# A change to a kernel

A Trainium2 kernel in raw Bass for eight cores. Each change is traced through the code before it is run; then its result is given, and at the end why.

## The inputs

From the reference program:

~~~python
kernel_name = 'mk_adaln_d1_jaxref_2048_dc5f6f'
~~~

The reference program's inputs, by name, type and shape, before any split over the cores:

~~~text
L0_attn_x: float32 [1, 8192, 2048]
L0_attn_Wq: float32 [2048, 2048]
L0_attn_Wk: float32 [2048, 2048]
L0_attn_Wv: float32 [2048, 2048]
L0_attn_Wo: float32 [2048, 2048]
L0_attn_bo: float32 [2048]
L0_attn_lq1: float32 [64]
L0_attn_lq2: float32 [64]
L0_attn_lk1: float32 [64]
L0_attn_lk2: float32 [64]
L0_ffn_w_gate: float32 [8192, 2048]
L0_ffn_w_up: float32 [8192, 2048]
L0_ffn_w_down: float32 [2048, 8192]
L0_c: float32 [1, 2048]
L0_wmod: float32 [2048, 12288]
~~~

## The kernel

This version passes the check below. Parts that the changes do not touch are left out, as marked.

~~~python
import numpy as np
import concourse.bass as bass
import concourse.mybir as mybir
from concourse.bass_utils import run_bass_kernel_spmd
F32 = mybir.dt.float32
BF16 = mybir.dt.bfloat16
I16 = mybir.dt.int16
FP8 = mybir.dt.float8e4
ALU = mybir.AluOpType
AF = mybir.ActivationFunctionType
AX = mybir.AxisListType
NCORE = 8
DIM = 2048
TOKC = 1024
NH = 16
D = 64
TWOH = 32
DI = 8192
LAM_INIT = 0.8 - 0.6 * float(np.exp(-0.3 * 12))
SCALE = D ** (-0.5)
EPS = 1e-5
QB = 128.0
C_FW = float(np.float32(1.0 / np.sqrt(DI)))
def _perm_qk():
    p = np.zeros(DIM, dtype=np.int64)
    for i in range(TWOH):
        pp, h = i // 16, i % 16
        for d in range(D):
            p[i * D + d] = h * 128 + 2 * d + pp
    return p
def _hadamard(n):
    h = np.array([[1.0]], dtype=np.float32)
    while h.shape[0] < n:
        h = np.block([[h, h], [h, -h]])
    return np.ascontiguousarray(h.astype(np.float32))
def build_program():
    nc = bass.Bass("TRN2", target_bir_lowering=False)
    def din(name, shape, dt=F32):
        return nc.dram_tensor(name, list(shape), dt, kind="ExternalInput").ap()
# ... lines 40 to 46 left out
    y = nc.dram_tensor("y", [DIM, TOKC], F32, kind="ExternalOutput").ap()
    x2scr = nc.dram_tensor("x2scr", [DIM, TOKC], F32, kind="Internal").ap()
    qscr = nc.dram_tensor("qscr", [DIM, TOKC], F32, kind="Internal").ap()
    kscr = nc.dram_tensor("kscr", [DIM, TOKC], F32, kind="Internal").ap()
    vscr = nc.dram_tensor("vscr", [TOKC, DIM], F32, kind="Internal").ap()
    tD = nc.dram_tensor("tD", [16 * 128, 8192], FP8, kind="Internal").ap()
    uscr = nc.dram_tensor("uscr", [4 * 128, 16384], F32, kind="Internal").ap()
    def sball(name, shape, dt=F32):
        return nc.sbuf_tensor(name, list(shape), dt).__enter__()
    AR = sball("AR", [128, 51968])
    CST = sball("CST", [128, 552])
# ... lines 58 to 70 left out
    PS = nc.psum_tensor("PS", [128, 4096], F32).__enter__()
    pbk = [PS[:, i * 512:(i + 1) * 512] for i in range(8)]
    def sem(name):
        return nc.semaphore(name).__enter__()
    KB = 256
    def arena(kb, cols):
        return AR[:, int(kb * KB):int(kb * KB) + cols]
    HHI = arena(0, 8192).bitcast(BF16)
    HLO = arena(32, 8192).bitcast(BF16)
    X = arena(64, 16384)
    NRING = 4
    def ring(n):
        return arena(128 + 8 * (n % NRING), 2048)
    def wbase(w):
        return 168 + 8 * (w % 4) if w < 48 else (112, 120, 96, 104)[w % 4]
    def whi(w):
        return arena(wbase(w), 1024).bitcast(BF16)
    def wlo(w):
        return arena(wbase(w) + 4, 1024).bitcast(BF16)
    PACC = arena(168, 2048)
    CROW = arena(176, 2048)[0:1, :]
    PROWA = arena(184, 1024)
    PROWB = arena(188, 1024)
    PSQ = [arena(192, 1024), arena(196, 1024)]
    GACC = [arena(64, 2048), arena(72, 2048), arena(80, 2048), arena(88, 2048)]
    def qkev(s):
        return arena(96 + 4 * (s % 3), 1024)
    Q2 = arena(64, 4096)
    K2 = arena(80, 4096)
    def vev(b):
        return arena(96 + 2 * (b % 3), 512)
    def ebuf(j):
        return arena(102 + 2 * (j % 4), 512)
    SHB = arena(110, 256)
    DBUF = arena(111, 256)
    DT = arena(112, 4096)
    AHI = arena(0, 8192).bitcast(BF16)
    ALO = arena(32, 8192).bitcast(BF16)
    def bdg(gr):
        return arena(64 + 8 * (gr % 2), 2048)
    def vgr(gr):
        return arena(80 + 8 * (gr % 2), 2048)
    def outs(j):
        return arena(102 + 2 * (j % 4), 512)
    def sqj(j):
        return arena(96 + 2 * (j % 3), 512)
    X2H = [arena(64, 8192), arena(168, 8192)]
    SACC = arena(160, 1024)
    QACC = arena(164, 1024)
    WSQ = arena(200, 512)
    BGATE = lamt[:, 32:48]
    WOU = [(fo, h) for fo in range(14) for h in range(2)]
    WOU += [(14, 0), (15, 0), (14, 1), (15, 1)]
    def x2c(fo, h):
        return X2H[h][:, fo * 512:(fo + 1) * 512]
    ROWA = [arena(112, 512), arena(16, 512)]
    ROWB = [arena(114, 512), arena(18, 512)]
    FTM = [arena(116, 512), arena(20, 512)]
    FACC = [arena(118, 1024), arena(22, 1024)]
    FDG = [arena(122, 512), arena(26, 512)]
    FM = [arena(124, 512), arena(28, 512)]
    SBC = [arena(126, 512), arena(200, 512)]
# ... lines 133 to 189 left out
    GVEC = [1, 0, 2, 3, 4, 5]
    ring_order = [("G", i) for i in range(32)] + [("W", 0), ("W", 1)]
    nm, ng = 0, 32
    WO_M = [3] * 12 + [2] * 2 + [0, 0]
    QK_T = [4] * 16 + [5] * 16
    QK_G = [3] * 8 + [2] * 20 + [0] * 4
# ... lines 196 to 209 left out
    for fo in range(16):
# ... lines 211 to 216 left out
    QK_SPILL = {pos[("W", s + 4)] + 1: s for s in range(30)}
    def ring_src(kind, i):
        if kind == "W":
            return wP[i * 128:(i + 1) * 128, :]
        if kind == "G":
            r = GVEC[i // 16] * 16 + i % 16
            return wmP[r * 128:(r + 1) * 128, :]
        src = (wgP, wuP, wdP)[i // 64]
        return src[(i % 64) * 128:(i % 64 + 1) * 128, :]
    def ring_wait(e, kind, i):
        n = pos[(kind, i)]
        e.wait_ge(ring_ld[n % NRING], 16 * (n // NRING + 1))
    def ring_slot(kind, i):
        return ring(pos[(kind, i)])
# ... lines 231 to 237 left out
        def qk_spill(s):
            dst = qscr if s < 16 else kscr
            fc = s % 16
            q.wait_ge(projev_done, 2 * s + 2)
            q.dma_start(out=dst[fc * 128:(fc + 1) * 128, :],
                        in_=qkev(s)).then_inc(qks_done[s % 3], 16)
        def v_spill(b):
            c, tp = b // 4, b % 4
            q.wait_ge(vev_done, b + 1)
            q.dma_start(
                out=vscr[tp * 256:(tp + 1) * 256, c * 256:(c + 1) * 256].rearrange(
                    "(b t) e -> t b e", t=128),
                in_=vev(b).rearrange("p (b e) -> p b e", b=2)).then_inc(vs_done[b % 3], 16)
        def qk_load(i):
            for j, (dst, src) in enumerate(((Q2, qscr), (K2, kscr))):
                for par in range(2):
                    t0 = i * 256 + par * 128
                    q.dma_start(
                        out=dst[64 * par:64 * par + 64, :].rearrange("p (i t) -> p i t", t=128),
                        in_=src.rearrange("(i d) t -> d i t", d=64)[:, :, t0:t0 + 128]
                    ).then_inc(qk_ld[2 * j + par], 16)
        def vg_load(gr):
            q.dma_start(
                out=vgr(gr).rearrange("p (g e) -> p g e", e=128),
                in_=vscr.rearrange("t (j e) -> (t j) e", e=128)[
                    gr * 2048:(gr + 1) * 2048, :].rearrange("(g p) e -> p g e", p=128)
            ).then_inc(vg_ld[gr % 2], 16)
        def xr_load(h, p):
            q.dma_start(
                out=X2H[h][:, p * 2048:(p + 1) * 2048].rearrange("p (c t) -> p c t", t=512),
                in_=xT[p * 512:(p + 1) * 512, h * 512:(h + 1) * 512].rearrange(
                    "(c p) t -> p c t", p=128)).then_inc(xr_ld[h][p], 16)
        def x2_spill(h, p, units):
            q.wait_ge(x2_done, units)
            q.dma_start(
                out=x2scr[p * 512:(p + 1) * 512, h * 512:(h + 1) * 512].rearrange(
                    "(c p) t -> p c t", p=128),
                in_=X2H[h][:, p * 2048:(p + 1) * 2048].rearrange("p (c t) -> p c t", t=512)
            ).then_inc(x2s_done[h][p], 16)
# ... lines 277 to 371 left out
        def mean(m):
            ring_wait(s_, "M", m)
            sl = ring_slot("M", m)
            s_.activation(sl, sl, AF.Abs, accum_out=redp[:, m:m + 1]).then_inc(mean_done, 1)
        def qk_evict(s, half):
            n = 2 * s + half
            s_.wait_ge(proj_done, n + 1)
            if s == 0:
                s_.wait_ge(hlo_done, 16)
            if half == 0 and s >= 3:
                s_.wait_ge(qks_done[s % 3], 16 * (s // 3))
            s_.activation(qkev(s)[:, half * 512:(half + 1) * 512], pbk[n % 4],
                          AF.Copy).then_inc(projev_done, 1)
        def v_evict(b):
            s_.wait_ge(v_done, b + 1)
            if b >= 3:
                s_.wait_ge(vs_done[b % 3], 16 * (b // 3))
            elif b == 0:
                for d in range(3):
                    s_.wait_ge(qks_done[d], 16 * (11 if d < 2 else 10))
            s_.activation(vev(b), pbk[b % 4], AF.Copy).then_inc(vev_done, 1)
        def sm_exp(i, hb):
            s_.wait_ge(smsub_done, 4 * i + 2 * hb + 2)
            for par in range(2):
                j = 4 * i + 2 * par + hb
                s_.activation(ebuf(j), ebuf(j), AF.Exp, scale=SCALE).then_inc(smexp_done, 1)
# ... lines 398 to 439 left out
        def a_hi(j):
            s_.wait_ge(tr_done, j + 1)
            s_.activation(
                AHI.rearrange("p (a t) -> p a t", t=1024)[:, :, j * 32:(j + 1) * 32],
                pbk[4 + j % 4].rearrange("p (t a) -> p a t", a=16),
                AF.Copy).then_inc(ahi_done, 1)
        def rms_root(j):
            rr = rmst[:, 80 + (j % 4) * 4:84 + (j % 4) * 4]
            s_.wait_ge(rms_rcp, j + 1)
            s_.activation(rr, rr, AF.Sqrt, scale=(1.0 - LAM_INIT) ** 2).then_inc(rms_sqrt, 1)
# ... lines 450 to 468 left out
        def x2_square(n):
            fo, h = WOU[n]
            s_.wait_ge(x2_done, n + 1)
            if n >= 1:
                s_.wait_ge(sacc_done, n)
            s_.activation(WSQ, x2c(fo, h), AF.Square).then_inc(x2sq_done, 1)
        s_.wait_ge(mv_ready, 6)
        for n, (fo, h) in enumerate(WOU):
# ... lines 477 to 486 left out
        def row_root(h):
            s_.wait_ge(ln_rcp, 2 + h)
            s_.activation(ROWA[h], ROWA[h], AF.Sqrt).then_inc(ln_sqrt, 1)
# ... lines 490 to 492 left out
    def at_pe(t):
        def stats_mm(ci):
            xc = X[:, ci * 1024:(ci + 1) * 1024]
            for half in range(2):
                t.matmul(pbk[half], ones128[:], xc[:, half * 512:(half + 1) * 512],
                         start=(ci == 0), stop=(ci == 15))
            t.wait_ge(sq_done, ci + 1)
            for half in range(2):
                mm = t.matmul(pbk[2 + half], ones128[:],
                              PSQ[ci % 2][:, half * 512:(half + 1) * 512],
                              start=(ci == 0), stop=(ci == 15))
            mm.then_inc(stat_mm, 1)
        def mv_sum(v, acc):
            t.wait_ge(gemv_done, 16 if v == 0 else 16 * v)
            if v >= 2:
                t.wait_ge(mv_ready, v - 1)
            else:
                t.wait_ge(stat_read, 1)
            bank = pbk[0] if v == 0 else pbk[6 + v % 2]
            for jb in range(16):
                mm = t.matmul(bank[:, jb:jb + 1], acc[:, jb * 128:(jb + 1) * 128],
                              ones128[:, 0:1], start=True, stop=True)
            mm.then_inc(mvsum_done, 1)
        def gemv_row(i):
            ci = i - 16
            ring_wait(t, "G", i)
            w = ring_slot("G", i)
            for nb in range(4):
                mm = t.matmul(pbk[4 + nb][0:1, :], cfm[:, ci:ci + 1],
                              w[:, nb * 512:(nb + 1) * 512], start=(ci == 0), stop=(ci == 15))
            mm.then_inc(gemvp_done, 1)
        def mv_turn():
            t.wait_ge(crow_a, 1)
            t.wait_ge(crow_v, 1)
            for jb in range(16):
                mm = t.matmul(pbk[1][:, jb:jb + 1], CROW[:, jb * 128:(jb + 1) * 128],
                              ones128[0:1, 0:1], start=True, stop=True)
            mm.then_inc(mvsum_done, 1)
# ... lines 531 to 568 left out
        SCORE_FIRST, SCORE_GROUP = 4, 24
# ... lines 570 to 616 left out
        def av(j):
# ... lines 618 to 625 left out
            for x in range(4):
                G = 4 * b + x
# ... lines 628 to 631 left out
        def tr(j):
            t.wait_ge(outs_done, j + 1)
            if j >= 4:
                t.wait_ge(ahi_done, j - 3)
                t.wait_ge(alo_done, j - 3)
            elif j == 0:
                t.wait_ge(smsub_done, 16)
            for x in range(4):
                mm = t.transpose(pbk[4 + j % 4][:, x * 128:(x + 1) * 128],
                                 outs(j)[:, x * 128:(x + 1) * 128], ident)
            mm.then_inc(tr_done, 1)
# ... lines 643 to 649 left out
        def ln2_sums(h):
            t.wait_ge(sacc_done, 30 + 2 * h)
            t.matmul(pbk[4 + 2 * h], ones128[:], SACC[:, h * 512:(h + 1) * 512],
                     start=True, stop=True)
            t.matmul(pbk[5 + 2 * h], ones128[:], QACC[:, h * 512:(h + 1) * 512],
                     start=True, stop=True).then_inc(ln2_mm, 1)
        def first_sums():
            ln2_sums(0)
            t.wait_ge(wm_red, 1)
            t.matmul(pbk[6][:, 0:3], ones128[:], redp[:, 192:195], start=True,
                     stop=True).then_inc(wm_mm, 1)
        for n, (fo, h) in enumerate(WOU):
# ... lines 662 to 672 left out
    def at_dve(v):
# ... lines 674 to 676 left out
        v.drain()
        v.tensor_reduce(lamt[:, 64:65], lamt[:, 0:64], axis=AX.X, op=ALU.add)
        v.drain()
        v.tensor_tensor(lamt[:, 0:64], lqk[:, 64:128], lqk[:, 192:256], op=ALU.mult)
        v.drain()
        v.tensor_reduce(lamt[:, 65:66], lamt[:, 0:64], axis=AX.X, op=ALU.add).then_inc(lam_sum, 1)
        v.wait_ge(lam_exp, 1)
        v.tensor_tensor(lamt[:, 68:69], lamt[:, 67:68], lamt[:, 66:67], op=ALU.subtract)
        v.drain()
        v.tensor_scalar(ppt[:, 0:1], lamt[:, 68:69], -LAM_INIT, None, op0=ALU.add)
        v.wait_ge(silu_c, 1)
        def gemv(i, acc):
            ci = i % 16
            ring_wait(v, "G", i)
            v.drain()
            w = ring_slot("G", i)
            if ci == 0:
                v.tensor_scalar(acc, w, cfm[:, 0:1], None, op0=ALU.mult).then_inc(gemv_done, 1)
            else:
                v.scalar_tensor_tensor(acc, w, cfm[:, ci:ci + 1], acc, op0=ALU.mult,
                                       op1=ALU.add).then_inc(gemv_done, 1)
        def mv_final(n):
            vec = GVEC[n]
# ... lines 700 to 702 left out
            if vec in (1, 4):
                v.tensor_scalar(mv, ps, 1.0, None, op0=ALU.add).then_inc(mv_ready, 1)
            elif vec in (0, 3):
                v.tensor_copy(mv, ps).then_inc(mv_ready, 1)
            else:
# ... lines 708 to 714 left out
                v.drain()
                v.scalar_tensor_tensor(mv, ga, -1.0, gb, op0=ALU.add,
                                       op1=ALU.mult).then_inc(mv_ready, 1)
                if vec == 2:
                    v.drain()
                    v.tensor_tensor(BGATE, mv, bofm, op=ALU.mult)
        def ln_rows(which, rowa, rowb, tm):
            v.tensor_scalar(tm, PS[:, 0:1024], 1.0 / DIM, None, op0=ALU.mult)
            st = v.tensor_scalar(rowa, PS[:, 1024:2048], 1.0 / DIM, EPS, op0=ALU.mult,
                                 op1=ALU.add)
            if which == 0:
                st.then_inc(stat_read, 1)
# ... lines 727 to 735 left out
        def xn(ci):
            xc = X[:, ci * 1024:(ci + 1) * 1024]
            v.tensor_tensor(xc, xc, PROWA, op=ALU.mult)
            v.drain()
            v.tensor_tensor(xc, xc, PROWB, op=ALU.add).then_inc(xn_done, 1)
        for i in range(16):
            gemv(i, PACC)
# ... lines 743 to 750 left out
        def w_lo(w):
            v.wait_ge(whi_done, w + 1)
            v.tensor_tensor(wlo(w), ring_slot("W", w), whi(w),
                            op=ALU.subtract).then_inc(wlo_done, 1)
# ... lines 755 to 757 left out
        for ci in range(16):
            v.wait_ge(hhi_done, ci + 1)
            v.scalar_tensor_tensor(HLO[:, ci * 1024:(ci + 1) * 1024],
                                   X[:, ci * 1024:(ci + 1) * 1024], mvec[:, ci:ci + 1],
                                   HHI[:, ci * 1024:(ci + 1) * 1024], op0=ALU.add,
                                   op1=ALU.subtract).then_inc(hlo_done, 1)
        w_lo(1)
# ... lines 765 to 772 left out
        def sm_front(j):
            i, par, hb = j // 4, (j // 2) % 2, j % 2
            bank = pbk[4 + 2 * par + hb]
            mx = rmst[:, 16 + (j % 4) * 16:32 + (j % 4) * 16]
            v.tensor_reduce(mx, bank.rearrange("p (g k) -> p g k", k=32), axis=AX.X, op=ALU.max)
            v.drain()
            v.tensor_tensor(ebuf(j).rearrange("p (g k) -> p g k", k=32),
                            bank.rearrange("p (g k) -> p g k", k=32),
                            mx.unsqueeze(2).broadcast_to((128, 16, 32)),
                            op=ALU.subtract).then_inc(smsub_done, 1)
        def sm_back(j):
            mx = rmst[:, 16 + (j % 4) * 16:32 + (j % 4) * 16]
            e3 = ebuf(j).rearrange("p (g k) -> p g k", k=32)
            v.wait_ge(smexp_done, 4 * (j // 4) + 2 * (j % 2) + (j // 2) % 2 + 1)
            v.tensor_reduce(mx, e3, axis=AX.X, op=ALU.add)
            v.drain()
            v.reciprocal(mx, mx)
# ... lines 790 to 795 left out
            v.scalar_tensor_tensor(DBUF.rearrange("p (g k) -> p g k", k=16),
                                   SHB.rearrange("p (g k) -> p g k", k=16), ppt[:, 0:1],
                                   e3[:, :, 0:16], op0=ALU.mult, op1=ALU.add)
            v.drain()
            v.transpose(DT[:, j * 256:(j + 1) * 256], DBUF).then_inc(dt_done, 1)
# ... lines 801 to 833 left out
        def a_lo(j):
            v.wait_ge(ahi_done, j + 1)
            v.tensor_tensor(
                ALO.rearrange("p (a t) -> p a t", t=1024)[:, :, j * 32:(j + 1) * 32],
                pbk[4 + j % 4].rearrange("p (t a) -> p a t", a=16),
                AHI.rearrange("p (a t) -> p a t", t=1024)[:, :, j * 32:(j + 1) * 32],
                op=ALU.subtract).then_inc(alo_done, 1)
        bd(0)
        bd(1)
        def rms_recip(j):
            ms = rmst[:, (j % 4) * 4:(j % 4) * 4 + 4]
            rr = rmst[:, 80 + (j % 4) * 4:84 + (j % 4) * 4]
            v.wait_ge(avsq_done, j + 1)
            v.tensor_scalar(rr, ms, 1.0 / 128.0, EPS, op0=ALU.mult, op1=ALU.add)
            v.drain()
            v.reciprocal(rr, rr).then_inc(rms_rcp, 1)
        def av_scale(j):
            rr = rmst[:, 80 + (j % 4) * 4:84 + (j % 4) * 4]
            v.wait_ge(rms_sqrt, j + 1)
            if j >= 4:
                v.wait_ge(tr_done, j - 3)
            v.tensor_tensor(outs(j).rearrange("p (g e) -> p g e", e=128),
                            pbk[j % 4].rearrange("p (g e) -> p g e", e=128),
                            rr.unsqueeze(2).broadcast_to((128, 4, 128)),
                            op=ALU.mult).then_inc(outs_done, 1)
# ... lines 859 to 871 left out
        def x2_evict(n):
# ... lines 873 to 877 left out
            v.scalar_tensor_tensor(x, pbk[n % 4], mvec[:, 32 + fo:33 + fo], x,
                                   op0=ALU.mult, op1=ALU.add).then_inc(x2_done, 1)
            v.drain()
            if fo == 0:
                v.tensor_copy(sa, x)
                v.wait_ge(x2sq_done, n + 1)
                v.tensor_copy(qa, WSQ).then_inc(sacc_done, 1)
            else:
                v.tensor_tensor(sa, sa, x, op=ALU.add)
                v.wait_ge(x2sq_done, n + 1)
                v.tensor_tensor(qa, qa, WSQ, op=ALU.add).then_inc(sacc_done, 1)
        for n, (fo, h) in enumerate(WOU[:30]):
            if h == 0 and fo < 14:
                w_lo(50 + fo)
            x2_evict(n)
            if n == 28:
                v.wait_ge(mean_done, 192)
                v.tensor_reduce(redp[:, 192:195],
                                redp[:, 0:192].rearrange("p (g k) -> p g k", k=64),
                                axis=AX.X, op=ALU.add).then_inc(wm_red, 1)
        v.wait_ge(wm_mm, 1)
        v.tensor_scalar(ppt[:, 1:4], pbk[6][:, 0:3], 1.0 / (DIM * DI), EPS, op0=ALU.mult,
                        op1=ALU.max)
        v.drain()
        v.reciprocal(ppt[:, 7:10], ppt[:, 1:4]).then_inc(wm_ready, 1)
        return x2_evict
    inv_dim = 1.0 / QB
    H2Q = [arena(0, 4096).bitcast(BF16), arena(16, 4096).bitcast(BF16)]
    TGU = arena(64, 4096).bitcast(BF16)
    TDN = arena(80, 2048).bitcast(FP8)
    RING = arena(104, 24576)
    GS = arena(96, 1024)
    SU = arena(100, 1024)
    def stage(t):
        return arena(32 + 8 * (t % 4), 2048)
    def stage16(t):
        return arena(32 + 8 * (t % 4), 1024).bitcast(I16)
    def tgu(k, which):
        if k < 4:
            return arena(128 + 8 * k + 4 * which, 1024).bitcast(BF16)
        s = (k % 2) * 2 + which
        return TGU[:, s * 2048:(s + 1) * 2048]
    def tdn(k):
        return TDN[:, (k % 4) * 2048:(k % 4) * 2048 + 2048]
    def gt(n):
        return arena(88 + 2 * (n % 2), 512)
    def vt(n):
        return arena(92 + 2 * (n % 2), 512)
    def slot(k, h):
        c = (k % 24) * 1024 + h * 512
        return RING[:, c:c + 512]
    gbank = [pbk[0], pbk[2]]
    ubank = [pbk[1], pbk[3]]
    NAHEAD = 6
    def hbank(n):
        return pbk[4 + n % 4] if n >= 2 * NAHEAD else pbk[6 + n % 2]
    def x16(h, c):
        return arena((64, 168)[h] + 8 * c, 1024).bitcast(I16)
    FCOL = colt[:, 0:4]
    UQ = arena(0, 16384)
    UQ5 = UQ.rearrange("p (a b c x) -> p a b c x", a=2, b=2, c=4)
    ZB = [arena(64, 8192).bitcast(BF16), arena(168, 8192).bitcast(BF16)]
    S16 = [arena(104, 2048).bitcast(I16), arena(112, 2048).bitcast(I16)]
    ABSB = arena(104, 4096)
    WDT = [arena(kb, 2048).bitcast(FP8) for kb in (120, 128, 136, 160)]
    XT = [arena(144, 1024), arena(148, 1024)]
    ACC = arena(152, 2048)
    QM = arena(96, 256)
    QS = arena(97, 256)
    QD = [arena(98, 256), arena(99, 256)]
    DG = arena(200, 256)
    YT = [arena(201, 256), arena(202, 256)]
    QCOL = colt[:, 4:6]
    aff_done = sem("aff_done")
    ln_done = sem("ln_done")
    lnm_done = sem("lnm_done")
    fmax_ready = sem("fmax_ready")
    ftr_done = sem("ftr_done")
    fdiag_ready = sem("fdiag_ready")
    fbc_done = sem("fbc_done")
    h2q_ready = sem("h2q_ready")
    stage_ld = [sem(f"stage_ld{i}") for i in range(4)]
    conv_done = sem("conv_done")
    clip_done = sem("clip_done")
    dst_done = [sem(f"dst_done{i}") for i in range(4)]
    g_done = sem("g_done")
    u_done = sem("u_done")
    scale_done = sem("scale_done")
    silu_done = sem("silu_done")
    prod_done = sem("prod_done")
    had_done = sem("had_done")
    even_done = sem("even_done")
    odd_done = sem("odd_done")
    lvl4_done = sem("lvl4_done")
    spill_done = [sem(f"spill_done{i}") for i in range(8)]
    uq_ld = [sem(f"uq_ld{i}") for i in range(4)]
    wd_ld = [sem(f"wd_ld{i}") for i in range(4)]
    xt_ld = [sem(f"xt_ld{i}") for i in range(2)]
    y_done = [sem(f"y_done{i}") for i in range(2)]
    lvl6_done = sem("lvl6_done")
    abs_done = sem("abs_done")
    fold_done = sem("fold_done")
    qmax_ready = sem("qmax_ready")
    qtr_done = sem("qtr_done")
    qdiag_ready = sem("qdiag_ready")
    qbc_done = sem("qbc_done")
    qmul_done = sem("qmul_done")
    z_ready = sem("z_ready")
    dn_done = sem("dn_done")
    dnev_done = sem("dnev_done")
    NB = 64
    NT = 3 * NB
    UN = [(k, 0) for k in range(NAHEAD)] + [(k, 1) for k in range(NAHEAD)]
    UN += [(k, h) for k in range(NAHEAD, NB) for h in range(2)]
    NPOS = {u: n for n, u in enumerate(UN)}
    ECNT, OCNT = [], []
    for n, (k, h) in enumerate(UN):
        ECNT.append((ECNT[-1] if n else 0) + (k % 2 == 0))
        OCNT.append((OCNT[-1] if n else 0) + (k % 2 == 1))
    def unit_tiles(n):
        k, h = UN[n]
        if k < NAHEAD and h == 0:
            return [(k + 1, 0), (k + 1, 1)] if k + 1 < NAHEAD else [(0, 2)]
        if k + 1 < NAHEAD:
            return [(k + 1, 2)] + ([(NAHEAD, 0)] if k + 2 == NAHEAD else [])
        if k + 1 == NAHEAD:
            return [(NAHEAD, 1)]
        if h == 0:
            return [(k, 2)] + ([(k + 1, 0)] if k + 1 < NB else [])
        return [(k + 1, 1)] if k + 1 < NB else []
    TILES = [(0, 0), (0, 1)]
    for n in range(2 * NB):
        TILES += unit_tiles(n)
    SEQ = {u: t for t, u in enumerate(TILES)}
    DSTORE = {SEQ[(k, 2)] + 4: k for k in range(NB)}
    def tile_src(t):
        k, which = TILES[t]
        return (wgP, wuP, wdP)[which][k * 128:(k + 1) * 128, :]
    def level_pairs(k):
        out = []
        for lv in (2, 3, 4):
            if (k + 1) % (1 << lv) == 0:
                half = 1 << (lv - 1)
                base = k + 1 - (1 << lv)
                for c in range(half):
                    out.append((lv, c, base + c, base + half + c))
        return out
    def slot1(k):
        c = (k % 24) * 1024
        return RING[:, c:c + 1024]
    def slots2(k):
        c = (k % 24) * 1024
        return RING[:, c:c + 2048]
    def pair_plan():
        due, queue = {}, []
        for n in range(2 * NB + 40):
            m = n - 2
            if 0 <= m < 2 * NB and UN[m][1] == 1 and UN[m][0] % 2 == 1:
                queue += level_pairs(UN[m][0])
            if queue:
                due[n] = queue.pop(0)
        return due
    PAIRS = pair_plan()
    NITER = max(PAIRS) + 1
    def spill_plan():
        plan, c4 = {}, 0
        for n in sorted(PAIRS):
            lv, c, ka, kb = PAIRS[n]
            if lv == 4:
                c4 += 1
                if c % 2 == 1:
                    after = min(3 * (n // 2) + 8, NT - 1)
                    plan.setdefault(after, []).append((c4, c // 2, ka - 1))
                    plan[after].append((c4, c // 2 + 4, kb - 1))
        return plan
    SPILLS = spill_plan()
    def emit_spill(q, count, piece, k):
        q.wait_ge(lvl4_done, count)
        for j in range(2):
            q.dma_start(
                out=uscr.rearrange("(q p) c -> p q c", p=128)[
                    :, :, (k + j) * 256:(k + j + 1) * 256],
                in_=slots2(k)[:, j * 1024:(j + 1) * 1024].rearrange(
                    "p (q t) -> p q t", q=4)).then_inc(spill_done[piece], 16)
    def emit_dstore(q, k):
        fo, sub = k // 4, k % 4
        q.wait_ge(clip_done, SEQ[(k, 2)] + 1)
        q.dma_start(out=tD[fo * 128:(fo + 1) * 128, sub * 2048:(sub + 1) * 2048],
                    in_=tdn(k)).then_inc(dst_done[k % 4], 16)
    def ffn_sp(q):
        q.wait_ge(wo_done, 32)
        for t in range(NT):
            if t >= 4:
                q.wait_ge(clip_done, t - 3)
            q.dma_start(out=stage(t), in_=tile_src(t)).then_inc(stage_ld[t % 4], 16)
            if t in DSTORE:
                emit_dstore(q, DSTORE[t])
            for count, piece, k in SPILLS.get(t, ()):
                emit_spill(q, count, piece, k)
        for t in range(NT, NT + 4):
            if t in DSTORE:
                emit_dstore(q, DSTORE[t])
        def wd_load(i):
            if i >= 64:
                return
            if i >= 4:
                q.wait_ge(dn_done, i - 3)
            q.dma_start(out=WDT[i % 4],
                        in_=tD[(i % 16) * 128:(i % 16 + 1) * 128, :]).then_inc(wd_ld[i % 4], 16)
        def xt_load(b):
            if b >= 16:
                return
            if b >= 2:
                q.wait_ge(y_done[b % 2], 16 * (b // 2))
            qi, f4 = b // 4, b % 4
            q.dma_start(
                out=XT[b % 2].rearrange("p (f t) -> p f t", t=256),
                in_=x2scr[f4 * 512:(f4 + 1) * 512,
                          qi * 256:(qi + 1) * 256].rearrange("(f p) t -> p f t", p=128)
            ).then_inc(xt_ld[b % 2], 16)
        for i in range(4):
            q.wait_ge(dst_done[i], 16 * (NB // 4))
        for i in range(8):
            q.wait_ge(spill_done[i], 32 * 4)
        for i in range(4):
            wd_load(i)
        for h in range(2):
            for p in range(4):
                q.wait_ge(x2s_done[h][p], 16)
        xt_load(0)
        xt_load(1)
        def y_store(b):
            qi, f4 = b // 4, b % 4
            q.wait_ge(dnev_done, 4 * b + 4)
            q.dma_start(
                out=y[f4 * 512:(f4 + 1) * 512,
                      qi * 256:(qi + 1) * 256].rearrange("(f p) t -> p f t", p=128),
                in_=XT[b % 2].rearrange("p (f t) -> p f t", t=256)
            ).then_inc(y_done[b % 2], 16)
        for i in range(64):
            wd_load(i + 4)
            if i % 4 == 0 and i >= 4:
                y_store(i // 4 - 1)
            if i % 4 == 2 and i >= 6:
                xt_load(i // 4 + 1)
        y_store(15)
        q.wait_ge(y_done[0], 16 * 8)
        q.wait_ge(y_done[1], 16 * 8)
    def ffn_act(s, row_root, x2_square):
        def conv(k, which):
            t = SEQ[(k, which)]
            s.wait_ge(stage_ld[t % 4], 16 * (t // 4 + 1))
            col = 7 + which
            s.activation(stage16(t), stage(t), AF.Identity,
                         scale=ppt[:, col:col + 1]).then_inc(conv_done, 1)
        def even_evict(n):
            k, h = UN[n]
            s.wait_ge(had_done, n + 1)
            if k >= 24:
                g, i = (k - 24) // 16, (k - 24) % 16
                s.wait_ge(spill_done[(i // 2) % 4 + 4 * (i >= 8)], 32 * (g + 1))
            s.activation(slot(k, h), hbank(n), AF.Copy).then_inc(even_done, 1)
        def affine(h, p):
            s.wait_ge(ln_done, 4 * h + p + 1)
            for ci in range(4 * p, 4 * p + 4):
                x = x2c(ci, h)
                s.activation(x, x, AF.Identity, bias=mvec[:, 48 + ci:49 + ci],
                             scale=mvec[:, 64 + ci:65 + ci]).then_inc(aff_done, 1)
        affine(0, 0)
        affine(0, 1)
        x2_square(31)
        affine(0, 2)
        affine(0, 3)
        s.wait_ge(wm_ready, 1)
        conv(0, 0)
        conv(0, 1)
        for k, which in unit_tiles(0):
            conv(k, which)
        row_root(1)
        for n in range(2 * NB + 2):
            if NAHEAD <= n < 2 * NB:
                for k, which in unit_tiles(n):
                    conv(k, which)
            m = n - 2
            if m >= 0 and UN[m][0] % 2 == 0:
                even_evict(m)
            if n < NAHEAD - 1:
                for k, which in unit_tiles(n + 1):
                    conv(k, which)
            if n < 2 * NB:
                s.wait_ge(scale_done, n + 1)
                s.activation(gt(n), gt(n), AF.Silu).then_inc(silu_done, 1)
            if n == 0:
                affine(1, 0)
            if n == 1:
                affine(1, 1)
            if n == 2:
                affine(1, 2)
                affine(1, 3)
        def uq_load(qi, c):
            s.dma_start(
                out=UQ.rearrange("p (g c x) -> p g c x", g=4, c=4)[:, :, c, :],
                in_=uscr[qi * 128:(qi + 1) * 128, :].rearrange(
                    "p (g c x) -> p g c x", g=4, c=4)[:, :, c, :]
            ).then_inc(uq_ld[c], 16)
        for i in range(8):
            s.wait_ge(spill_done[i], 32 * 4)
        s.wait_ge(u_done, 2 * NB)
        s.wait_ge(clip_done, NT)
        for c in range(4):
            uq_load(0, c)
        for qi in range(4):
            for c in range(4):
                s.wait_ge(lvl6_done, 4 * qi + c + 1)
                if c >= 1:
                    s.wait_ge(fold_done, 4 * qi + c)
                s.activation(ABSB.rearrange("p (g x) -> p g x", g=4),
                             UQ.rearrange("p (g c x) -> p g c x", g=4, c=4)[:, :, c, :],
                             AF.Abs).then_inc(abs_done, 1)
            if qi < 3:
                for c in range(4):
                    s.wait_ge(qmul_done, 4 * qi + c + 1)
                    uq_load(qi + 1, c)
    def ffn_pe(t):
        def fmax_turn(h):
            t.wait_ge(fmax_ready, h + 1)
            for j in range(4):
                mm = t.transpose(pbk[4][:, j * 128:(j + 1) * 128],
                                 FACC[h][:, j * 128:(j + 1) * 128], ident)
            mm.then_inc(ftr_done, 1)
        def fmax_spread(h):
            t.wait_ge(fdiag_ready, h + 1)
            for j in range(4):
                mm = t.matmul(pbk[5][:, j * 128:(j + 1) * 128], ones128[:],
                              FDG[h][:, j * 128:(j + 1) * 128], start=True, stop=True)
            mm.then_inc(fbc_done, 1)
        fmax_turn(0)
        fmax_spread(0)
        def gu(n):
            k, h = UN[n]
            for which, bank, done in ((0, gbank[n % 2], g_done), (1, ubank[n % 2], u_done)):
                if h == 0:
                    t.wait_ge(clip_done, SEQ[(k, which)] + 1)
                if n >= 2:
                    if n == 5 and which == 1:
                        fmax_spread(1)
                    if which == 0:
                        t.wait_ge(scale_done, n - 1)
                    else:
                        t.wait_ge(prod_done, n - 1)
                w = tgu(k, which)
                for ci in range(16):
                    if n in (0, NAHEAD) and which == 0 and ci % 4 == 0:
                        t.wait_ge(h2q_ready, 4 * h + ci // 4 + 1)
                    mm = t.matmul(bank[:, :], w[:, ci * 128:(ci + 1) * 128],
                                  H2Q[h][:, ci * 512:(ci + 1) * 512],
                                  start=(ci == 0), stop=(ci == 15))
                mm.then_inc(done, 1)
        def had(n):
            t.wait_ge(prod_done, n + 1)
            j = n - 2 if n < 2 * NAHEAD else n - 4
            if j >= 0 and n not in (2 * NAHEAD, 2 * NAHEAD + 1):
                if UN[j][0] % 2 == 0:
                    t.wait_ge(even_done, ECNT[j])
                else:
                    t.wait_ge(odd_done, OCNT[j])
            t.matmul(hbank(n), hadt, vt(n), start=True, stop=True).then_inc(had_done, 1)
        for n in range(2 * NB):
            if n == 5:
                fmax_turn(1)
            gu(n)
            if n >= 1:
                had(n - 1)
        had(2 * NB - 1)
        def qmax_transpose(qi):
            t.wait_ge(qmax_ready, qi + 1)
            for j in range(2):
                mm = t.transpose(pbk[4][:, j * 128:(j + 1) * 128],
                                 ACC[:, j * 128:(j + 1) * 128], ident)
            mm.then_inc(qtr_done, 1)
        def qmax_spread(qi):
            t.wait_ge(qdiag_ready, qi + 1)
            for j in range(2):
                mm = t.matmul(pbk[5][:, j * 128:(j + 1) * 128], ones128[:],
                              DG[:, j * 128:(j + 1) * 128], start=True, stop=True)
            mm.then_inc(qbc_done, 1)
        t.wait_ge(odd_done, NB)
        qmax_transpose(0)
        qmax_spread(0)
        for qi in range(4):
            z = ZB[qi % 2]
            for fo in range(16):
                i = qi * 16 + fo
                t.wait_ge(wd_ld[i % 4], 16 * (i // 4 + 1))
                if i >= 4:
                    t.wait_ge(dnev_done, i - 3)
                w = WDT[i % 4]
                for c in range(4):
                    if fo == 0:
                        t.wait_ge(z_ready, 4 * qi + c + 1)
                    for g in range(4):
                        for x in range(4):
                            kk = 16 * g + 4 * c + x
                            mm = t.matmul(pbk[i % 4][:, 0:256], w[:, kk * 128:(kk + 1) * 128],
                                          z[:, kk * 256:(kk + 1) * 256],
                                          start=(c == 0 and g == 0 and x == 0),
                                          stop=(c == 3 and g == 3 and x == 3))
                mm.then_inc(dn_done, 1)
                if qi < 3 and fo == 7:
                    qmax_transpose(qi + 1)
                if qi < 3 and fo == 8:
                    qmax_spread(qi + 1)
    def ffn_dve(v, x2_evict):
        def f0_read(h):
            v.wait_ge(ln2_mm, h + 1)
            v.tensor_scalar(FTM[h], pbk[4 + 2 * h], 1.0 / DIM, None, op0=ALU.mult)
            v.tensor_scalar(ROWA[h], pbk[5 + 2 * h], 1.0 / DIM, EPS, op0=ALU.mult, op1=ALU.add)
        def f0_rows(h):
            v.drain()
            v.tensor_tensor(ROWB[h], FTM[h], FTM[h], op=ALU.mult)
            v.drain()
            v.tensor_tensor(ROWA[h], ROWA[h], ROWB[h], op=ALU.subtract)
            v.drain()
            v.reciprocal(ROWA[h], ROWA[h]).then_inc(ln_rcp, 1)
            v.wait_ge(ln_sqrt, 2 + h)
            v.scalar_tensor_tensor(ROWB[h], FTM[h], -1.0, ROWA[h], op0=ALU.mult, op1=ALU.mult)
            v.drain()
        def f0_norm(h, p):
            v.wait_ge(x2s_done[h][p], 16)
            x4 = X2H[h][:, p * 2048:(p + 1) * 2048].rearrange("p (r t) -> p r t", t=512)
            sc = v.tensor_tensor(x4, x4, ROWA[h].unsqueeze(1).broadcast_to((128, 4, 512)),
                                 op=ALU.mult)
            if h == 1 and p >= 1:
                sc.then_inc(lnm_done, 1)
                return
            v.drain()
            v.tensor_tensor(x4, x4, ROWB[h].unsqueeze(1).broadcast_to((128, 4, 512)),
                            op=ALU.add).then_inc(ln_done, 1)
        def f0_max(h, part):
            v.wait_ge(aff_done, 16 * h + 8 * part + 8)
            v.tensor_reduce(FACC[h][:, part * 512:(part + 1) * 512],
                            X2H[h][:, part * 4096:(part + 1) * 4096].rearrange(
                                "p (c t) -> p t c", t=512),
                            axis=AX.X, op=ALU.max, apply_absolute_value=True)
        def f0_fold(h):
            v.drain()
            v.tensor_tensor(FACC[h][:, 0:512], FACC[h][:, 0:512], FACC[h][:, 512:1024],
                            op=ALU.max).then_inc(fmax_ready, 1)
        def f0_diag(h):
            v.wait_ge(ftr_done, h + 1)
            v.tensor_reduce(FCOL, pbk[4].rearrange("p (j c) -> p j c", c=128),
                            axis=AX.X, op=ALU.max)
            v.drain()
            for j in range(4):
                dg = v.tensor_scalar(FDG[h][:, j * 128:(j + 1) * 128], ident, FCOL[:, j:j + 1],
                                     None, op0=ALU.mult)
            dg.then_inc(fdiag_ready, 1)
        def f0_scale(h):
            v.wait_ge(fbc_done, h + 1)
            v.tensor_scalar(FM[h], pbk[5], EPS, None, op0=ALU.max)
            v.drain()
            v.reciprocal(SBC[h], FM[h])
            v.tensor_scalar(GS[:, h * 512:(h + 1) * 512], FM[h], ppt[:, 1:2], inv_dim,
                            op0=ALU.mult, op1=ALU.mult)
            v.tensor_scalar(SU[:, h * 512:(h + 1) * 512], FM[h], ppt[:, 2:3], inv_dim,
                            op0=ALU.mult, op1=ALU.mult)
            v.drain()
            v.tensor_scalar(SBC[h], SBC[h], QB, None, op0=ALU.mult)
            v.drain()
        def f0_quant(h, c):
            v.tensor_tensor(
                x16(h, c).rearrange("p (r t) -> p r t", t=512),
                X2H[h][:, c * 2048:(c + 1) * 2048].rearrange("p (r t) -> p r t", t=512),
                SBC[h].unsqueeze(1).broadcast_to((128, 4, 512)), op=ALU.mult)
            v.drain()
            v.tensor_scalar(H2Q[h][:, c * 2048:(c + 1) * 2048], x16(h, c), 127.0, None,
                            op0=ALU.min).then_inc(h2q_ready, 1)
        def clip(k, which):
            v.wait_ge(conv_done, SEQ[(k, which)] + 1)
            st = stage16(SEQ[(k, which)])
            if which == 2:
                if k >= 4:
                    v.wait_ge(dst_done[k % 4], 16 * (k // 4))
                v.tensor_scalar(tdn(k), st, 1.0, -1.0, op0=ALU.min,
                                op1=ALU.max, saturate=False).then_inc(clip_done, 1)
            else:
                if k >= NAHEAD:
                    v.wait_ge(u_done, NPOS[(k - 2, 1)] + 1)
                v.tensor_scalar(tgu(k, which), st, 1.0, -1.0, op0=ALU.min,
                                op1=ALU.max).then_inc(clip_done, 1)
        f0_read(0)
        f0_rows(0)
        x2_evict(30)
        f0_norm(0, 0)
        f0_norm(0, 1)
        x2_evict(31)
        f0_norm(0, 2)
        f0_norm(0, 3)
        f0_max(0, 0)
        f0_max(0, 1)
        f0_fold(0)
        f0_read(1)
        f0_diag(0)
        clip(0, 0)
        clip(0, 1)
        f0_scale(0)
        for c in range(4):
            f0_quant(0, c)
        v.drain()
        for n in range(NITER):
            h = UN[n][1] if n < 2 * NB else 0
            if 1 <= n <= 2 * NB:
                m = n - 1
                v.wait_ge(u_done, m + 1)
                v.wait_ge(silu_done, m + 1)
                if m >= 2:
                    v.wait_ge(had_done, m - 1)
                v.tensor_tensor(vt(m), gt(m), ubank[m % 2][:, :],
                                op=ALU.mult).then_inc(prod_done, 1)
            m = n - 2
            if 0 <= m < 2 * NB and UN[m][0] % 2 == 1:
                km, hm = UN[m]
                v.wait_ge(had_done, m + 1)
                v.wait_ge(even_done, ECNT[NPOS[(km - 1, hm)]])
                v.tensor_tensor(slot(km, hm), slot(km - 1, hm), hbank(m), op=ALU.subtract)
                v.tensor_tensor(slot(km - 1, hm), slot(km - 1, hm), hbank(m),
                                op=ALU.add).then_inc(odd_done, 1)
            if n == 5:
                f0_diag(1)
            if n < 2 * NB:
                for kt, which in unit_tiles(n):
                    clip(kt, which)
            if n == 0:
                f0_rows(1)
                f0_norm(1, 0)
            elif n == 1:
                f0_norm(1, 1)
                f0_norm(1, 2)
                f0_norm(1, 3)
            elif n == 2:
                f0_max(1, 0)
            elif n == 3:
                f0_max(1, 1)
                f0_fold(1)
            elif n == 5:
                f0_scale(1)
                for c in range(4):
                    f0_quant(1, c)
            if n in PAIRS:
                lv, c, ka, kb = PAIRS[n]
                A, B = slot1(ka), slot1(kb)
                v.drain()
                v.tensor_tensor(A, A, B, op=ALU.add)
                v.drain()
                bt = v.scalar_tensor_tensor(B, B, -2.0, A, op0=ALU.mult, op1=ALU.add)
                if lv == 4:
                    bt.then_inc(lvl4_done, 1)
            if n < 2 * NB:
                v.wait_ge(g_done, n + 1)
                v.tensor_tensor(gt(n), gbank[n % 2][:, :], GS[:, h * 512:(h + 1) * 512],
                                op=ALU.mult).then_inc(scale_done, 1)
        def dn_evict(i):
            qi, fo = i // 16, i % 16
            b = i // 4
            v.wait_ge(dn_done, i + 1)
            if i % 4 == 0:
                v.wait_ge(xt_ld[b % 2], 16 * (b // 2 + 1))
            v.tensor_tensor(YT[i % 2], pbk[i % 4][:, 0:256], QD[qi % 2], op=ALU.mult)
            v.drain()
            xo = XT[b % 2][:, (fo % 4) * 256:(fo % 4 + 1) * 256]
            v.scalar_tensor_tensor(xo, YT[i % 2], mvec[:, 80 + fo:81 + fo], xo,
                                   op0=ALU.mult, op1=ALU.add).then_inc(dnev_done, 1)
        def fold(qi, c):
            v.wait_ge(abs_done, 4 * qi + c + 1)
            if c == 0:
                if qi >= 1:
                    v.wait_ge(qtr_done, qi)
                v.tensor_tensor(ACC, ABSB[:, 0:2048], ABSB[:, 2048:4096],
                                op=ALU.max).then_inc(fold_done, 1)
            else:
                v.tensor_tensor(ABSB[:, 0:2048], ABSB[:, 0:2048], ABSB[:, 2048:4096],
                                op=ALU.max)
                v.drain()
                v.tensor_tensor(ACC, ACC, ABSB[:, 0:2048],
                                op=ALU.max).then_inc(fold_done, 1)
        for qi in range(4):
            prev = 16 * (qi - 1)
            for c in range(4):
                v.wait_ge(uq_ld[c], 16 * (qi + 1))
                v.tensor_tensor(UQ5[:, :, 0, c, :], UQ5[:, :, 0, c, :], UQ5[:, :, 1, c, :],
                                op=ALU.add)
                v.drain()
                v.scalar_tensor_tensor(UQ5[:, :, 1, c, :], UQ5[:, :, 1, c, :], -2.0,
                                       UQ5[:, :, 0, c, :], op0=ALU.mult, op1=ALU.add)
                v.drain()
                if c >= 1:
                    fold(qi, c - 1)
                if qi >= 2 and c == 0:
                    dn_evict(prev - 2)
                elif qi >= 1 and c >= 1:
                    dn_evict(prev + (0, 0, 2, 4)[c])
                v.tensor_tensor(UQ5[:, 0, :, c, :], UQ5[:, 0, :, c, :], UQ5[:, 1, :, c, :],
                                op=ALU.add)
                v.drain()
                v.scalar_tensor_tensor(UQ5[:, 1, :, c, :], UQ5[:, 1, :, c, :], -2.0,
                                       UQ5[:, 0, :, c, :], op0=ALU.mult,
                                       op1=ALU.add).then_inc(lvl6_done, 1)
                if qi >= 2 and c == 0:
                    dn_evict(prev - 1)
                elif qi >= 1 and c >= 1:
                    dn_evict(prev + (0, 1, 3, 5)[c])
            fold(qi, 3)
            v.drain()
            for w in (1024, 512, 256):
                mx = v.tensor_tensor(ACC[:, 0:w], ACC[:, 0:w], ACC[:, w:2 * w], op=ALU.max)
                if w > 256:
                    v.drain()
            mx.then_inc(qmax_ready, 1)
            if qi >= 1:
                dn_evict(prev + 6)
            v.wait_ge(qtr_done, qi + 1)
            v.tensor_reduce(QCOL, pbk[4][:, 0:256].rearrange("p (j c) -> p j c", c=128),
                            axis=AX.X, op=ALU.max)
            v.drain()
            for j in range(2):
                dg = v.tensor_scalar(DG[:, j * 128:(j + 1) * 128], ident, QCOL[:, j:j + 1],
                                     None, op0=ALU.mult)
            dg.then_inc(qdiag_ready, 1)
            if qi >= 1:
                dn_evict(prev + 7)
                dn_evict(prev + 8)
            v.wait_ge(qbc_done, qi + 1)
            sur = SU[:, qi * 256:(qi + 1) * 256]
            v.tensor_tensor(QM, pbk[5][:, 0:256], sur, op=ALU.mult)
            v.drain()
            v.tensor_scalar(QM, QM, C_FW, EPS, op0=ALU.mult, op1=ALU.max)
            v.drain()
            v.reciprocal(QS, QM)
            v.tensor_scalar(QD[qi % 2], QM, ppt[:, 3:4], inv_dim, op0=ALU.mult, op1=ALU.mult)
            v.drain()
            v.scalar_tensor_tensor(QS, QS, QB * C_FW, sur, op0=ALU.mult, op1=ALU.mult)
            v.drain()
            if qi >= 2:
                v.wait_ge(dn_done, 16 * (qi - 1))
            elif qi == 0:
                for j in range(4):
                    v.wait_ge(dst_done[j], 16 * (NB // 4))
            z5 = ZB[qi % 2].rearrange("p (g c x) -> p g c x", g=4, c=4)
            for c in range(4):
                s16 = S16[c % 2].rearrange("p (g x) -> p g x", g=4)
                for a in range(2):
                    qm = v.tensor_tensor(
                        s16[:, 2 * a:2 * a + 2, :].rearrange("p g (i t) -> p g i t", t=256),
                        UQ5[:, a, :, c, :].rearrange("p g (i t) -> p g i t", t=256),
                        QS.unsqueeze(1).unsqueeze(1).broadcast_to((128, 2, 4, 256)),
                        op=ALU.mult)
                qm.then_inc(qmul_done, 1)
                v.drain()
                v.tensor_scalar(z5[:, :, c, :], s16, 127.0, None,
                                op0=ALU.min).then_inc(z_ready, 1)
                if qi >= 1:
                    dn_evict(prev + 9 + c)
                    if c == 3:
                        dn_evict(prev + 13)
        dn_evict(46)
        dn_evict(47)
        for i in range(48, 64):
            dn_evict(i)
    def ffn_pool(g):
        for p in range(1, 4):
            g.wait_ge(lnm_done, p)
            x4 = X2H[1][:, p * 2048:(p + 1) * 2048].rearrange("p (r t) -> p r t", t=512)
            g.tensor_tensor(x4, x4, ROWB[1].unsqueeze(1).broadcast_to((128, 4, 512)),
                            op=ALU.add).then_inc(ln_done, 1)
    with nc.Block() as blk:
        @blk.gpsimd
        def _(g):
            ffn_pool(g)
        @blk.sync
        def _(q):
            at_sp(q)
            ffn_sp(q)
        @blk.scalar
        def _(s):
            row_root, x2_square = at_act(s)
            ffn_act(s, row_root, x2_square)
        @blk.tensor
        def _(t):
            at_pe(t)
            ffn_pe(t)
        @blk.vector
        def _(v):
            x2_evict = at_dve(v)
            ffn_dve(v, x2_evict)
    return nc
def _tile_rows(w):
    return np.ascontiguousarray(
        w.reshape(64, 128, 16, 128).transpose(0, 3, 2, 1).reshape(64 * 128, 2048))
def _tile_out(w):
    return w.reshape(16, 128, 16, 128).transpose(0, 3, 2, 1).reshape(16 * 128, 2048)
def _tile_cols(w):
    return w.reshape(8, 256, 2, 8, 128).transpose(0, 2, 4, 3, 1).reshape(16 * 128, 2048)
# ... lines 1580 to 1619 left out
~~~

## The check

Each version is built for the chip and then run in the instruction-level simulator with its race detector on. The run must end, and the outputs must be finite and agree with the reference within bounds. A version can fail by a data race, a semaphore race, a deadlock, NaN or inf, wrong values, a read of memory that it has not written, or a refusal by the build. The simulator fills memory that was never written with NaN and refuses most reads of bytes that still belong to an earlier tile.

## Change 1, to the kernel above

~~~diff
--- before.py
+++ after.py
@@ -971,6 +971,7 @@
     lvl4_done = sem("lvl4_done")
     spill_done = [sem(f"spill_done{i}") for i in range(8)]
     uq_ld = [sem(f"uq_ld{i}") for i in range(4)]
+    uq0_ld = [sem(f"uq0_ld{i}") for i in range(4)]
     wd_ld = [sem(f"wd_ld{i}") for i in range(4)]
     xt_ld = [sem(f"xt_ld{i}") for i in range(2)]
     y_done = [sem(f"y_done{i}") for i in range(2)]
@@ -1099,6 +1100,7 @@
             q.wait_ge(dst_done[i], 16 * (NB // 4))
         for i in range(8):
             q.wait_ge(spill_done[i], 32 * 4)
+        q.wait_ge(uq0_ld[3], 16)
         for i in range(4):
             wd_load(i)
         for h in range(2):
@@ -1181,11 +1183,18 @@
                     "p (g c x) -> p g c x", g=4, c=4)[:, :, c, :]
             ).then_inc(uq_ld[c], 16)
         for i in range(8):
-            s.wait_ge(spill_done[i], 32 * 4)
+            s.wait_ge(spill_done[i], 32 * 3)
         s.wait_ge(u_done, 2 * NB)
         s.wait_ge(clip_done, NT)
-        for c in range(4):
-            uq_load(0, c)
+        for g in range(3):
+            s.dma_start(out=UQ[:, g * 4096:(g + 1) * 4096],
+                        in_=uscr[0:128, g * 4096:(g + 1) * 4096]).then_inc(uq0_ld[g], 16)
+        s.wait_ge(lvl4_done, 32)
+        s.dma_start(out=UQ[:, 12288:16384].rearrange("p (k t) -> p k t", t=256),
+                    in_=RING[:, 0:16384].rearrange("p (k t) -> p k t", t=1024)[:, :, 0:256]
+                    ).then_inc(uq0_ld[3], 16)
+        for i in range(8):
+            s.wait_ge(spill_done[i], 32 * 4)
         for qi in range(4):
             for c in range(4):
                 s.wait_ge(lvl6_done, 4 * qi + c + 1)
@@ -1283,9 +1292,9 @@
                                           start=(c == 0 and g == 0 and x == 0),
                                           stop=(c == 3 and g == 3 and x == 3))
                 mm.then_inc(dn_done, 1)
-                if qi < 3 and fo == 7:
+                if qi < 3 and fo == (9 if qi == 0 else 7):
                     qmax_transpose(qi + 1)
-                if qi < 3 and fo == 8:
+                if qi < 3 and fo == (10 if qi == 0 else 8):
                     qmax_spread(qi + 1)
     def ffn_dve(v, x2_evict):
         def f0_read(h):
@@ -1460,16 +1469,25 @@
                 v.drain()
                 v.tensor_tensor(ACC, ACC, ABSB[:, 0:2048],
                                 op=ALU.max).then_inc(fold_done, 1)
+        for a in range(2):
+            ge, go = (UQ[:, (2 * a + b) * 4096:(2 * a + b + 1) * 4096] for b in range(2))
+            v.wait_ge(uq0_ld[2 * a], 16)
+            v.wait_ge(uq0_ld[2 * a + 1], 16)
+            v.tensor_tensor(ge, ge, go, op=ALU.add)
+            v.drain()
+            v.scalar_tensor_tensor(go, go, -2.0, ge, op0=ALU.mult, op1=ALU.add)
+            v.drain()
         for qi in range(4):
             prev = 16 * (qi - 1)
             for c in range(4):
-                v.wait_ge(uq_ld[c], 16 * (qi + 1))
-                v.tensor_tensor(UQ5[:, :, 0, c, :], UQ5[:, :, 0, c, :], UQ5[:, :, 1, c, :],
-                                op=ALU.add)
-                v.drain()
-                v.scalar_tensor_tensor(UQ5[:, :, 1, c, :], UQ5[:, :, 1, c, :], -2.0,
-                                       UQ5[:, :, 0, c, :], op0=ALU.mult, op1=ALU.add)
-                v.drain()
+                if qi >= 1:
+                    v.wait_ge(uq_ld[c], 16 * qi)
+                    v.tensor_tensor(UQ5[:, :, 0, c, :], UQ5[:, :, 0, c, :], UQ5[:, :, 1, c, :],
+                                    op=ALU.add)
+                    v.drain()
+                    v.scalar_tensor_tensor(UQ5[:, :, 1, c, :], UQ5[:, :, 1, c, :], -2.0,
+                                           UQ5[:, :, 0, c, :], op0=ALU.mult, op1=ALU.add)
+                    v.drain()
                 if c >= 1:
                     fold(qi, c - 1)
                 if qi >= 2 and c == 0:
~~~

### Trace

1. The diff, in order.
   - Four semaphores `uq0_ld[0..3]` are added.
   - SP: `q.wait_ge(uq0_ld[3], 16)` is added before the first `wd_load`.
   - ACT: the eight `spill_done` waits drop from 128 to `32 * 3` = 96. Three DMAs fill UQ columns 0:12288 from `uscr` rows 0:128. After `lvl4_done` 32, one DMA copies RING columns into UQ 12288:16384. The wait for 128 follows these.
   - PE: for qi 0, `qmax_transpose(1)` and `qmax_spread(1)` move to fo 9 and fo 10.
   - DVE: the first butterfly of qi 0 moves ahead of the loop, one pass per `a`. For qi >= 1, `uq_ld[c]` is awaited at `16 * qi`.

2. Does the RING copy hold the right values?
   - `slot1(k)` starts at (k % 24)*1024. For k = 48..63, k % 24 = 0..15, which is RING columns 0:16384.
   - The spill sends `(q t)` with t = 256, so quarter 0 is columns 0:256 of each slot. `uscr` puts piece k at column k*256, and 48*256 = 12288.
   - Both sides of the copy are [128, 16, 256] F32 in SBUF, with partitions in dim 0. The values match what `uscr` would have supplied.

3. Are those slots finished at `lvl4_done` 32?
   - Each k with (k+1) % 16 == 0 gives eight level-4 pairs, and four groups give 32 in all.
   - k = 63, h = 1 is unit 127, so its pairs enter the queue at n = 129. Level 2 takes 129-130, level 3 takes 131-134 and level 4 takes 135-142.
   - `bt.then_inc(lvl4_done, 1)` sits on B, and `v.drain()` stands between A and B. The count 32 therefore covers both halves and the lower levels.

4. Does anything overwrite RING or UQ too early?
   - RING slots 0..15 lie at 104..168 KB. `WDT` (120, 128, 136, 160) and `XT` (144, 148) are loaded by SP after the new wait on `uq0_ld[3]`.
   - `ABSB` at 104 is written by ACT after `spill_done` 128 and `lvl6_done`. The latter follows DVE's wait on `uq0_ld[3]`. `ACC` follows `abs_done`.
   - UQ covers `H2Q` and the stages. `u_done` 128 and `clip_done` NT still precede every UQ load. These lines close the overwrites.

5. Is the DVE arithmetic unchanged?
   - UQ5 is (a b c x) with x = 1024, so `ge` is b = 0 and `go` is b = 1, 4096 columns each, covering all four c.
   - a = 0 waits `uq0_ld[0]` and `[1]`; a = 1 waits `[2]` and `[3]`. Drains follow both operations.
   - In qi 1 the first `uq_ld[c]` increment gives 16 and the wait is 16; in qi 3 it is 48. The counts agree.

6. Can the PE move hang?
   - At i = 9, PE needs `dnev_done` 6. DVE in qi 1 evicts 0..5 before `qmax_ready`, then evicts 6, then waits `qtr_done` 2.
   - PE finishes i = 9 and transposes. i = 10 needs `dnev_done` 7, which eviction 6 supplies. DVE then issues DG, evicts 7 and 8, and waits `qbc_done` 2, which fo 10 supplies.
   - SP's `y_store(1)` needs eviction 7, and `wd_load(12)` is already issued before it. No cycle appears.

7. What does `spill_done[i] >= 96` prove?
   - Every group adds two DMAs of +16 to each piece semaphore. Groups 0..2 make 96 and group 3 makes 128. The old wait for 128 needed all of them, so it was unambiguous. The new value can be met only by the intended six DMAs if group 3's are not yet able to increment, or if group 2's are known to have landed.

8. Pieces 0..3.
   - `even_evict` for k = 56..62 has g = 2 and i = 0, 2, 4, 6, so it waits 96 on pieces 0, 1, 2, 3.
   - Group 3's level-4 pairs need those evictions, since DVE waits `even_done` for the odd partners. Group 3's spills therefore start only after 96 was seen on pieces 0..3. These are closed.

9. Pieces 4..7.
   - The index is `(i // 2) % 4 + 4 * (i >= 8)`. k = 40..55 gives g = 1 and a wait of only 64 on all pieces. k = 64 and above does not exist, so no wait of 96 on pieces 4..7 occurs before the new one.
   - Group 2's spills are issued by SP, the last planned after t = 3*(110//2)+8 = 173. Group 3's all fall at t = 191, because `min(..., NT - 1)` caps them. Between them SP waits on `clip_done` and `lvl4_done`, and no printed line there waits on `spill_done[4..7]`.

10. Could ACT's new waits order group 3 some other way?
    - The spill of pieces 0 and 4 in group 3 waits `lvl4_done` 26, met by DVE at n = 136. ACT's loop ends at n = 129, and DVE's tail pairs wait for nothing that ACT does after it.
    - SP may therefore issue group 3's piece-4 DMAs before, during or after ACT's wait for 96.
    - An interleaving: five of piece 4's first six DMAs have landed (80), the remaining group 2 DMA has not, and one group 3 DMA adds 16. The semaphore reads 96 and ACT proceeds.

11. Does the shared SP queue remove that interleaving?
    - The Trainium skill's page "DMA: Bandwidth & Descriptors" says completion is not FIFO per issuing engine. It also says two in-flight DMAs sharing a semaphore can satisfy a wait meant for the earlier one.
    - Issue order on SP does not close the question. ACT's load of UQ 8192:12288 could then read `uscr` columns that group 2 has not finished writing. The later wait for 128 comes after that load is issued.

12. Other places. `uq0_ld[g]` each receive one DMA, so their waits at 16 are unambiguous. The four DMAs write disjoint UQ columns. Four more semaphores are a small growth; the full total cannot be formed from the printed lines.

13. Forecast. The rearranged loads, the RING copy and the PE order all close. The open point is the wait at 96 on `spill_done[4..7]`, which unordered group 3 increments can also meet. In time group 2 is issued some thirty units earlier, so values would likely come out right. The ordering itself is missing on every schedule, and a detector that works on ordering should report the semaphore first, ahead of the data race on `uscr` that follows from it. A pass remains possible if the detector treats one queue's completions as ordered.

Verdict before the run: it fails with a semaphore race (chance of passing: 30 in 100).

### Result

The version passed the check. It also gave the right result on a Trainium2 chip.

## Why change 1 passed

A near version failed with a data race:

~~~text
RaceCondition: Single-core race (core 0)
WRITE(AR) without proper synchronization with prior op READ(AR) that updates uq0_ld3 to 16, but this WRITE only waited on uq0_ld3 >= 0. Both are SDMA packets (numbered per (queue, engine) ring, over the whole run, in the order their producers registered them): prior is packets on HWDGE queue of Activation (qActDynamicHW) engines 0,1,2,3,4,5,6,7,8,9,10,11,12,13,14,15 (#3 on engine 0); current is packets on HWDGE queue of SP (qSPDynamicHW) engines 0,1,2,3,4,5,6,7,8,9,10,11,12,13,14,15 (#773 on engine 0): different DMA queues, and nothing but a waited semaphore orders packets across queues. Remed [cut]
[cut]
~~~

From that version to this one:

~~~diff
--- before.py
+++ after.py
@@ -1101,4 +1101,5 @@
         for i in range(8):
             q.wait_ge(spill_done[i], 32 * 4)
+        q.wait_ge(uq0_ld[3], 16)
         for i in range(4):
             wd_load(i)
~~~

The easiest break is reuse of RING. The new ACT copy reads `RING[:, 0:16384]`, which spans 104 to 168 KB. SP then loads `WDT` at 120, 128, 136 and 160, and `XT` at 144 and 148. The old spill waits cover only the spills' reads of those bytes, so `q.wait_ge(uq0_ld[3], 16)` before the first `wd_load` is needed to cover the copy's read.

The near version differs only by that line. Its message names a READ(AR) that updates `uq0_ld3` to 16 on the Activation queue and an SP-queue WRITE(AR) that waited on `uq0_ld3 >= 0`. The write is likely a `wd_load`. The message states the rule: only a waited semaphore orders packets across queues.

The lowered wait at 96 holds too. Group 2's last spill is planned after tile 173, and the loads of tiles 174 to 191 follow it on the same SP queue. All split 128 partitions, so k is 16. Before its new wait ACT has passed `s.wait_ge(stage_ld[t % 4], 16 * (t // 4 + 1))` for every tile. The DMA page says an engine's semaphore increment lands only after its earlier writes, so group 2 has landed by then.

The trace in hindsight. Steps 10 and 11 went wrong. "one group 3 DMA adds 16" while a group 2 DMA is outstanding cannot happen. Step 9 searched between the groups only for waits on `spill_done[4..7]` and passed over the `stage_ld` waits. Group 3's spills are issued after tile 191's load, behind `q.wait_ge(clip_done, t - 3)`, which is 188 there; tiles 174 to 187 had therefore been loaded and converted.

Step 11 took "completion is not FIFO" as general. The page's case is a later DMA on fewer engines; here both have k = 16, and the strongly ordered increment on each engine comes after that engine's earlier spill writes. Step 13's claim that the ordering is missing on every schedule, and the `uscr` race it derived, are false. The passing version has neither fault. Step 4 did close the risk that the near version shows.

To carry over. When a wait on a DMA semaphore is lowered below its final count, check whether a later DMA on the same queue, using all the same engines, is already awaited before the newer increments or the wait. When a DMA on another queue newly reads a buffer, check that its next overwriter is ordered after that read, for instance by a wait on that DMA's own semaphore, directly or through another engine that has waited on it.
